# A change to a kernel

A Trainium2 kernel in raw Bass. Each change is traced through the code before it is run; then its result is given, and at the end why.

## The inputs

From the reference program:

~~~python
kernel_name = 'mk_decoder_postln_d1_seqx_r8_22f5be'
~~~

The reference program's inputs, by name, type and shape:

~~~text
x: float32 [4, 256, 256]
ctx_1024: float32 [4, 64, 128]
L0_attn_ln_in_w: float32 [256]
L0_attn_in_proj_w: float32 [1024, 256]
L0_attn_conv_w: float32 [512, 4]
L0_attn_conv_b: float32 [512]
L0_attn_x_proj_w: float32 [160, 512]
L0_attn_dt_ln_w: float32 [128]
L0_attn_b_ln_w: float32 [16]
L0_attn_c_ln_w: float32 [16]
L0_attn_dt_proj_w: float32 [512, 128]
L0_attn_dt_proj_b: float32 [512]
L0_attn_A_log: float32 [512, 16]
L0_attn_D_param: float32 [512]
L0_attn_out_proj_w: float32 [256, 512]
L0_attn_ln_ff_w: float32 [256]
L0_attn_router_w: float32 [8, 256]
L0_attn_w1: float32 [8, 704, 256]
L0_attn_w3: float32 [8, 704, 256]
L0_attn_w2: float32 [8, 256, 704]
L0_xattn_Wq: float32 [256, 2048]
L0_xattn_Wk: float32 [128, 2048]
L0_xattn_Wv: float32 [128, 2048]
L0_xattn_Wo: float32 [2048, 256]
L0_xattn_gq: float32 [128]
L0_xattn_gk: float32 [128]
L0_ffn_w_gate: float32 [704, 256]
L0_ffn_w_up: float32 [704, 256]
L0_ffn_w_down: float32 [256, 704]
L0_ffn_up_reorder_index: int32 [256]
L0_ffn_down_reorder_index: int32 [704]
~~~

## The kernel

This version passes the check below. Parts that the changes do not touch are left out, as marked.

~~~python
from contextlib import ExitStack
import numpy as np
import concourse.bass as bass
from concourse import mybir
F32, BF16 = mybir.dt.float32, mybir.dt.bfloat16
I32, U32 = mybir.dt.int32, mybir.dt.uint32
ALU, ACT, AX = mybir.AluOpType, mybir.ActivationFunctionType, mybir.AxisListType
P = 128
BATCH, SEQ, D = 4, 256, 256
T = BATCH * SEQ
TILES = T // P
HALF_TILES = TILES // 2
# ... lines 13 to 18 left out
E, FF = 8, 704
FCH = -(-FF // P)
# ... lines 21 to 45 left out
def build(nc, inp, out):
    with ExitStack() as ctx:
# ... lines 48 to 52 left out
        def view(at_kb, shape, dt=F32, rows=P):
            size = int(np.prod(shape)) * (2 if dt == BF16 else 4)
            assert at_kb * 1024 + size <= ARENA_KB * 1024 and size % 4 == 0
            at = int(at_kb * 256)
            v = arena[0:rows, at:at + size // 4]
            if dt != F32:
                v = v.bitcast(dt)
            dims = ["a", "b", "c"][:len(shape)]
            if len(shape) > 1:
                v = v.rearrange(f"p ({' '.join(dims)}) -> p {' '.join(dims)}", **dict(zip(dims[1:], shape[1:])))
            return v
# ... lines 64 to 78 left out
        xpad = view(0, [CI, BATCH, SEQ + TAPS - 1])
        u, rv = view(0, [2, T]), view(8, [2, T])
        w_in, hT, conv = view(16.5, [KD, 2 * DI]), view(24.5, [KD, T]), view(32.5, [2, T])
        zsT, xc, dt = view(40.5, [TILES, DI]), view(56.5, [CI, T]), view(72.5, [CI, T])
        dtx, dtxT, ym = view(16.5, [CI, T]), view(88.5, [TILES, DI]), view(88.5, [TILES, DI])
        ymT = [view(40.5, [CI, HALF]), view(48.5, [CI, HALF])]
        xdb, junk = view(163, [TILES, XP]), view(168, [TILES, XP])
        sdtx, h = [view(0, [HALF_TILES, DI]), view(155, [HALF_TILES, DI])], view(8, [2, T])
        c_bc = view(104.5, [C_BUFS, HALF])
        dtnT, c_rows = view(173, [T]), view(177, [T], rows=NS)
        hC, dA = view(130.5, [2, T]), view(138.5, [2, T])
        squares = [view(at, [T]) for at in (119.5, 123.5, 130.5, 134.5)]
        xn = view(130.5, [TILES, D])
        w_x, w_dt, w_out, w_outT = view(146.5, [CI, XP]), view(149, [DI]), view(34.5, [CI, DE]), view(155, [KD, DI])
        w_moe = [view(163, [MOE_W]), view(16.5, [MOE_W])]
        res, hn = view(0, [TILES, D]), view(8, [TILES, D])
        row_in, xT, hid = view(56.5, [D]), view(57.5, [KD, P]), view(58.5, [FCH, P])
        act_g3, y_row = view(61.5, [3, 2 * P]), view(64.5, [D])
        at_pos, at_tile = view(104.5, [PICKS, P], BF16), view(108.5, [PICKS, 3, COLS], BF16)
        y_got = [view(163, [TILES, D]), view(171, [TILES, D])]
        w_router = sb("w_router", [P, KD, E])
        w_route = sb("w_route", [P, KD, E])
        x_logit = sb("x_logit", [P, TILES, E])
        x_rms = sb("x_rms", [P, TILES])
        logit = sb("logit", [P, TILES, E])
        prob = sb("prob", [P, TILES, E])
        best = sb("best", [P, TILES, 8])
        best_at = sb("best_at", [P, TILES, 8], U32)
        best_f = sb("best_f", [P, TILES, 2])
        picked = sb("picked", [P, 2, TILES, E])
        both = sb("both", [P, E, TILES], BF16)
        up_to = sb("up_to", [P, E, TILES], BF16)
        same_e = sb("same_e", [P, E, TILES])
        iota_e = sb("iota_e", [P, E])
        place = sb("place", [P, TILES, E])
        stat = sb("stat", [P, 4, TILES])
        count = sb("count", [P, 4, E])
        count_i = sb("count_i", [P, E], I32)
        iota_tile = sb("iota_tile", [P, COLS])
        iota_pos = sb("iota_pos", [P, P], BF16)
        iota_i = sb("iota_i", [P, 2, TILES])
        after_p = sb("after_p", [P, 1])
        ones16 = sb("ones16", [P, P], BF16)
        bounds = sb("bounds", [P, E + 1], I32)
        slot = sb("slot", [P, PICKS], I32)
        slot_part = sb("slot_part", [P, 2, PICKS], I32)
        slot_f = sb("slot_f", [P, 2, PICKS])
        row_of = sb("row_of", [P, COLS], U32)
        result_of = sb("result_of", [P, COLS], U32)
        pos_of = sb("pos_of", [P, COLS])
        row_now = sb("row_now", [P, 1], U32)
        result_now = sb("result_now", [P, 1], U32)
        bn = sb("bn", [P, TILES, 6])
        mv = sb("mv", [P, TILES, 2])
        ctxT = view(127.5, [KVT])
        vw = view(90.5, [PAIRS, BATCH, D])
        w_v, vT, w_o = view(119.5, [HEADS * DH]), view(131, [HEADS, KVT]), view(147, [HEADS, D])
        w_k, k_raw, k_sq = view(40.5, [HEADS * DH]), view(131, [2, HEADS * DH]), view(48.5, [2, 2, HALF])
        kT = view(147, [HEADS, KVT])
        w_qT, w_q = view(0, [HEADS, D]), view(16.5, [KD, HEADS * DH])
        qk = [view(40.5, [BATCH, HEADS, KV]), view(123, [BATCH, HEADS, KV])]
        x1T, x_now, q_junk = view(147, [KD, T]), view(155, [2, KD, P]), view(157, [2, HALF])
        shift, soft, pT = view(163, [2, HEADS, KV]), view(171, [2, HEADS, KV]), view(0, [2, PAIRS, P])
        gqk = sb("gqk", [P, 1])
        k_ms = sb("k_ms", [P, 2 * HEADS])
        k_rs = sb("k_rs", [P, 2 * HEADS])
        top = sb("top", [P, 2, HEADS])
        q_ms = sb("q_ms", [P, 2, HEADS])
        q_rs = sb("q_rs", [P, 2, HEADS])
        total_e = sb("total_e", [P, 2, HEADS])
        up_row, down_row = view(96, [D]), view(97, [FF])
        up_equal, down_equal = view(104.5, [KD, D]), view(106.5, [FCH, FF])
        down_diag, up_diag = view(90, [FCH, P]), view(93, [KD, P])
        up_mask, down_mask = sb("up_mask", [P, D]), view(96, [FPAD])
        w_raw = [view(72.5, [FCH, D]), view(78.5, [FCH, D]), view(84.5, [KD, FF])]
        w_size = [view(66.5, [FCH * D]), view(66.5, [FCH * D]), view(90, [KD * FF])]
        w_fp8 = [view(34.5, [FCH, D], BF16), view(37.5, [FCH, D], BF16), view(181, [KD, FPAD], BF16)]
        w_fp8T = [view(73.5, [KD, FPAD], BF16), view(76.5, [KD, FPAD], BF16), view(84.5, [FCH, D], BF16)]
        diag = [view(87.5, [FCH, P]), view(66.5, [FCH, P]), view(69.5, [KD, P])]
        scale_rows = [view(56.5, [FPAD]), view(59.5, [FPAD]), view(62.5, [D])]
# ... lines 159 to 167 stand in the diff
        tile_bn = sb("tile_bn", [P, 2, 6])
        tile_var = sb("tile_var", [P, 2])
        tile_rs = sb("tile_rs", [P, 2])
        tile_scale = sb("tile_scale", [P, 2])
        tile_inv = sb("tile_inv", [P, 2])
        iota_p = sb("iota_p", [P, FCH])
        gather_at = sb("gather_at", [P, FCH], I32)
        w_max = sb("w_max", [P, 3, FCH])
        w_inv = sb("w_inv", [P, 3, FCH])
        w_scale = sb("w_scale", [P, 3, FCH])
        xmax = sb("xmax", [P, TILES])
        xinv = sb("xinv", [P, TILES])
        xscale = sb("xscale", [P, TILES])
        tmax = sb("tmax", [P, 1])
        tinv = sb("tinv", [P, 1])
        tscale = sb("tscale", [P, 2])
        ident16 = sb("ident16", [P, P], BF16)
        c_dram = nc.dram_tensor("c_dram", (NS, T), F32).ap()
        hn_rows = nc.dram_tensor("hn_rows", (1 + T, D), F32).ap()
        moe_out = nc.dram_tensor("moe_out", (1 + 2 * T, D), F32).ap()
        ps = ctx.enter_context(nc.psum_tensor("ps", [P, 8, HALF], F32))
        names = """ld_x ld_small ld_win ld_proj consts pads sumsq1 ms_ready rstd
            xn hs_psum hsT in_psum in_out conv_acc conv_out xproj_psum xdb_sb xdbn
            dtn_psum bc_psum dtn_sb dt_psum dt_act softplus square_ready factor_taken a_exp a_ready c_scaled c_stored b_scaled
            ld_c0 ld_c1 ld_c2 ld_c3 rows_float compared indexed dtx_done dtxT_psum dtxT_done xcd_done sdtx_ready da_ready dbx_ready
            scan_done hc_done y_summed ym_done ymT_psum ymT_done out_psum dve_chain ld_cols tables zero_set res_done sumsq3 hn_done hn_stored
            win_scaled routing routing_psum ld_out logit_sub y_free marked route_psum
            routed index_set ld_rows ld_w0 ld_w1 gathered0
            gathered1 xT_psum xT_done gu_psum gate_act hid_done y_psum y_ready y_stored x1_sum waited
            bn3 eps3 rstd_x1 x1_done ld_v ld_o ld_k ld_qT ld_q kv_psum kv_out k_squared
            k_ms k_normed x1T_psum x1T_done x_now_ready q_psum q_squared q_eps q_rstd s_psum s_taken
            s_shifted s_exp s_soft pT_psum pT_done attn_psum attn_taken eps4 rstd_x2 ld_idx ld_down gathered_w0
            gathered_w1 iota_done counted spread_psum spread_done quantised wT_psum wT_done x_quant xT8_psum xT8_done
# ... lines 201 to 206 stand in the diff
        FP8_TURNS = {4: 2, 5: 0, 7: 1}
        K_AT, KT_AT, QK_AT = 3 * PAIRS, 4 * PAIRS, 5 * PAIRS
        QUARTERS = range(4)
        K_TURNS, KT_TURNS, NORM_TURNS = {3 + q: q for q in QUARTERS}, {6: 0, 7: 1}, {4 + q: q for q in QUARTERS}
        @block.sync
        def _(sp):
            def load(dst, src, signal):
                sp.dma_start(dst, src).then_inc(s[signal], 16)
            load(x[:, :, :], inp["x"].rearrange("b s d -> (b s) d").rearrange("(i p) d -> p i d", p=P), "ld_x")
            load(w_in[:, :, :], inp["w_in"], "ld_win")
            load(cols[:, :], inp["cols"], "ld_cols")
            load(gather_at[:, :], inp["down_at"], "ld_idx")
            load(up_row.bitcast(I32), inp["up_index"].partition_broadcast(P), "ld_idx")
            load(down_row.bitcast(I32), inp["down_index"].partition_broadcast(P), "ld_idx")
            load(c_ln[:, :], inp["c_ln"], "ld_small")
            load(b_ln_row[:, :], inp["b_ln"].partition_broadcast(P), "ld_small")
            load(lane[:, :, :], inp["lane"], "ld_small")
            load(w_x[:, :, :], inp["w_x"], "ld_proj")
            load(w_dt[:, :], inp["w_dt"], "ld_proj")
            load(w_raw[2], inp["w_down"], "ld_down")
            load(w_router[:, :, :], inp["w_router"], "ld_small")
            load(w_outT[:, :, :], inp["w_outT"], "ld_proj")
            sp.wait_ge(s["zero_set"], 1)
            load(hn_rows[0:1, :], zero[:, :], "hn_stored")
            sp.wait_ge(s["conv_out"], CI)
            load(w_out[:, :, 0:D], inp["w_out"], "ld_out")
            def load_weights(e):
                sp.dma_start(w_moe[e % 2], inp["w_moe"][e]).then_inc(s[f"ld_w{e % 2}"], 16)
            def load_c_row(m):
                half, n = divmod(m, NS)
                load(c_bc[:, m % C_BUFS, :], c_dram[n:n + 1, half * HALF:(half + 1) * HALF].partition_broadcast(P), f"ld_c{m % C_BUFS}")
            sp.wait_ge(s["c_scaled"], 1)
            sp.dma_start(c_dram, c_rows).then_inc(s["c_stored"], 16)
            sp.wait_ge(s["c_stored"], 16)
            for m in range(C_BUFS):
                load_c_row(m)
            sp.wait_ge(s["dt_psum"], 2 * CI)
            sp.wait_ge(s["b_scaled"], 2)
            load_weights(0)
            sp.wait_ge(s["softplus"], CI)
            load(ctxT, inp["ctxT"], "ld_v")
            load(w_v, inp["w_v"], "ld_v")
            sp.wait_ge(s["dtxT_psum"], 2 * CI)
            load_weights(1)
            for m in range(C_BUFS, 2 * NS):
                sp.wait_ge(s["hc_done"], 2 * (m - C_BUFS) + 2)
                load_c_row(m)
            for half in range(2):
                tiles = slice(half * HALF_TILES, (half + 1) * HALF_TILES)
                sp.wait_ge(s["hn_done"], (half + 1) * HALF_TILES)
                sp.dma_start(hn_rows[1 + half * HALF:1 + (half + 1) * HALF, :].rearrange("(i p) d -> p i d", p=P), hn[:, tiles, :]).then_inc(s["hn_stored"], 16)
            sp.wait_ge(s["xT_psum"], 2)
            load(w_k, inp["w_k"], "ld_k")
            sp.wait_ge(s["hn_stored"], 48)
            load(w_qT, inp["w_qT"], "ld_qT")
            sp.wait_ge(s["routed"], 1)
            for e in range(1, E - 1):
                done = sp.value_load(bounds[0:1, e:e + 1], min_val=1, max_val=OUT_TILES)
                sp.wait_ge(s["y_ready"], done + 1)
                load_weights(e + 1)
            total = sp.value_load(bounds[0:1, E:E + 1], min_val=E, max_val=OUT_TILES)
            sp.wait_ge(s["y_stored"], total * 16)
            for half in range(2):
                for k in range(2):
                    at = 1 + k * T + half * HALF
                    load(y_got[k][:, half * HALF_TILES:(half + 1) * HALF_TILES, :], moe_out[at:at + HALF, :].rearrange("(i p) d -> p i d", p=P), f"gathered{half}")
            load(w_q, inp["w_q"], "ld_q")
            o = out.rearrange("b s d -> (b s) d").rearrange("(i p) d -> p i d", p=P)
            for half in range(2):
                tiles = slice(half * TILES // 2, (half + 1) * TILES // 2)
                sp.wait_ge(s["out_done"], (half + 1) * TILES // 2)
                sp.dma_start(o[:, tiles, :], x[:, tiles, :]).then_inc(s["stored"], 16)
            sp.wait_ge(s["stored"], 32)
        @block.gpsimd
        def _(pool):
            pool.memset(ident[:, :], 0.0).then_inc(s["pads"], 1)
            pool.wait_ge(s["pads"], 1)
            pool.affine_select(out=ident[:, :], in_=ident[:, :], compare_op=ALU.not_equal, fill=1.0, base=0,
                               pattern=[[-1, P]], channel_multiplier=1).then_inc(s["consts"], 1)
            pool.memset(zero[:, :], 0.0).then_inc(s["zero_set"], 1)
# ... lines 287 to 417 left out
            pool.memset(t_fp8[:, FF:], 0.0).then_inc(s["iota_done"], 1)
            with pool.Fori(0, TILES // 2) as turn:
                for j in range(2):
# ... lines 421 to 424 left out
                    pool.tensor_tensor(prod, gate_s[:, j, :], up_s[:, j, :], ALU.mult).then_inc(s["prod_done"], 1)
# ... lines 426 to 428 left out
        def _(act):
# ... lines 430 to 629 left out
            def scale_row(i):
                act.wait_ge(s["t_scaled"], i + 1)
                nc.scalar.activation(t_in, prod, ACT.Identity, scale=tinv[:, 0:1]).then_inc(s["t_in_ready"], 1)
                act.wait_ge(s["t_in_ready"], i + 2)
                nc.scalar.activation(t_size, t_in, ACT.Abs, scale=ROUND_AT).then_inc(s["t_size_ready"], 1)
# ... lines 635 to 651 left out
        def _(dve):
# ... lines 653 to 694 left out
            def quantise(m, parts=range(6)):
                mask, chunks, width = ((up_mask[:, :], FCH, D), (up_mask[:, :], FCH, D), (down_mask[:, 0:FF], KD, FF))[m]
# ... lines 697 to 716 left out
                if 5 in parts:
                    link(nc.vector.tensor_tensor(w_fp8[m][:, :, 0:width], size, w, ALU.subtract))
                    if m == 2:
                        link(nc.vector.memset(w_fp8[m][:, :, FF:], 0.0))
# ... lines 721 to 1006 left out
            in_two = lambda v: v[:, 0:FF].rearrange("p (a b) -> p a b", a=2)
# ... lines 1008 to 1010 left out
            def take_gate_and_up(i, j):
                dve.wait_ge(s["ff_psum"], i + 1)
                nc.vector.tensor_tensor(in_two(gate_s[:, j, :]), ps[:, 0:2, 0:FF // 2], in_two(scale_rows[0]), ALU.mult).then_inc(s["ff_in"], 1)
                nc.vector.scalar_tensor_tensor(in_two(up_s[:, j, :]), ps[:, 2:4, 0:FF // 2], xscale[:, bass.ds(i, 1)], in_two(scale_rows[1]),
                                               ALU.mult, ALU.mult).then_inc(s["ff_read"], 1)
            def hidden(i, j):
                dve.wait_ge(s["prod_done"], i + 1)
                link_ff(nc.vector.tensor_reduce(tmax[:, :], prod, axis=AX.X, op=ALU.max, apply_absolute_value=True), i, 1)
                link_ff(nc.vector.tensor_scalar(tscale[:, j:j + 1], tmax[:, :], 1.0 / FP8_MAX, None, ALU.mult), i, 2)
                nc.vector.reciprocal(tinv[:, :], tscale[:, j:j + 1]).then_inc(s["t_scaled"], 1)
            def round_hidden(i):
                dve.wait_ge(s["t_size_ready"], i + 1)
                nc.vector.scalar_tensor_tensor(t_in, t_size, LEAST_ADDED, t_in, ALU.max, ALU.add).then_inc(s["ff_chain"], 1)
            def keep_rounded(i):
                dve.wait_ge(s["ff_chain"], 3 * i + 3)
                dve.wait_ge(s["t_psum"], i + 1)
                nc.vector.scalar_tensor_tensor(t_fp8[:, 0:FF], t_size, LEAST_ADDED, t_in, ALU.max, ALU.subtract).then_inc(s["t_done"], 1)
            def scale_result(i, j):
                dve.wait_ge(s["y2_psum"], i + 2)
                dve.wait_ge(s["y2_read"], i + 1)
                nc.vector.scalar_tensor_tensor(y_s, ps[:, 5, 0:D], tscale[:, j:j + 1], scale_rows[2], ALU.mult, ALU.mult).then_inc(s["y_scaled"], 1)
            def add_result(i):
                dve.wait_ge(s["y_scaled"], i + 1)
                nc.vector.tensor_tensor(x[:, bass.ds(i, 1), :], x[:, bass.ds(i, 1), :], y_s.unsqueeze(1), ALU.add).then_inc(s["y2_read"], 1)
# ... lines 1035 to 1072 left out
        def _(pe):
# ... lines 1074 to 1415 left out
            def gate_and_up(i):
                pe.wait_ge(s["ff_read"], i + 1)
                for m in range(2):
                    for part in range(2):
                        for k in range(KD):
                            ins = nc.tensor.matmul(ps[:, 2 * m + part, 0:FF // 2], qxT[:, k, bass.ts(i, P)], w_fp8T[m][:, k, part * FF // 2:(part + 1) * FF // 2],
# ... lines 1422 to 1445 left out
def kernel(**inputs):
# ... lines 1447 to 1459 left out
    for e in range(E):
        for k, name in enumerate(("w1", "w3")):
            at = k * KD * FPAD
            w_moe[e, :, at:at + KD * FPAD].reshape(P, KD, FPAD)[:, :, :FF] = chunked(a(name)[e].T)
        w2 = np.zeros((FPAD, D), np.float32)
        w2[:FF] = a("w2")[e].T
# ... lines 1466 to 1468 left out
    down_at[:FF] = down
# ... lines 1470 to 1489 left out
~~~

## The check

Each version is built for the chip and then run in the instruction-level simulator with its race detector on. The run must end, and the outputs must be finite and agree with the reference within bounds. A version can fail by a data race, a semaphore race, a deadlock, NaN or inf, wrong values, a read of memory that it has not written, or a refusal by the build. The simulator fills memory that was never written with NaN and refuses most reads of bytes that still belong to an earlier tile.

## Change 1, to the kernel above

~~~diff
--- before.py
+++ after.py
@@ -159,9 +159,8 @@
         x_in, x_size = view(66.5, [2, D]), view(68.5, [2, D])
         qx, qxT = view(32.5, [TILES, D], BF16), view(36.5, [KD, T], BF16)
         gate_s, up_s = view(0, [2, FF]), view(6, [2, FF])
-        prod, t_in, t_size = view(12, [FF]), view(15, [FF]), view(18, [FF])
+        prod, t_in = view(12, [FF]), view(15, [FF])
         t_fp8, t_fp8T = view(21, [FPAD], BF16), view(23, [FCH, P], BF16)
-        y_s = view(25, [D])
         up_col = sb("up_col", [P, KD])
         down_col = sb("down_col", [P, FCH])
         down_one = sb("down_one", [P, FCH])
@@ -201,6 +200,8 @@
             ff_psum ff_read ff_gate ff_in t_scaled t_in_ready t_size_ready x2_stats x2_chain prod_done t_done t_psum
             tT_done y2_psum y2_read y_scaled attn_chain ff_chain bn5 eps5 rstd_out out_done stored""".split()
         s = {n: sem(n) for n in names}
+        tail = ps[:, 6:8, :].rearrange("p a b -> p (a b)")
+        t_size, y_s = tail[:, 0:FF], tail[:, FF:FF + D]
         block = ctx.enter_context(nc.Block())
         HID_BUFS = 3
         VW_STEPS = {0: 6, 1: 4, 2: 4, 3: 2}
~~~

### Trace

1. The diff, hunk by hunk.
 - Hunk 1a: `t_size` leaves `view(18, [FF])`; `prod` (12 KB) and `t_in` (15 KB) stay in the SBUF arena.
 - Hunk 1b: `y_s = view(25, [D])` is removed.
 - Hunk 2: `tail` flattens `ps[:, 6:8, :]`; `t_size` is columns 0:704, `y_s` is columns 704:960. No semaphore, wait or increment changes.

2. Layout. T = 1024. The arena offsets fit HALF = 512, so a row of `ps` is 512 fp32 = 2048 bytes, one bank. `tail` has 1024 columns and 704 + 256 = 960 fits. `t_size` takes all of bank 6 and columns 0 to 191 of bank 7. `y_s` takes columns 192 to 447 of bank 7. The bytes are disjoint, but both tensors occupy bank 7 on all four quadrants. The two banks are adjacent, so the flattening is one contiguous run. SBUF use only falls.

3. Is each operand legal?
 - `activation(t_size, t_in, ACT.Abs, scale=ROUND_AT)`: ScalarE writes 704 fp32 to PSUM, a 4-byte dtype, within its free-size limit.
 - `round_hidden`: `t_size` is in PSUM, `t_in` in SBUF; one PSUM tensor input.
 - `keep_rounded`: `t_size` in PSUM, `t_in` in SBUF, output `t_fp8` in SBUF.
 - `scale_result`: inputs `ps[:, 5, 0:D]` and SBUF `scale_rows[2]`, output fp32 in PSUM.
 - `add_result`: `x` in SBUF, `y_s` in PSUM.
 No instruction has two PSUM tensor inputs. The printed GpSimd multiply touches `prod`, `gate_s`, `up_s`, all SBUF. Legality closes.

4. Is anything read before it is written? Round i: Abs writes all 704 columns, then `t_size_ready` reaches i+1 before `round_hidden(i)` reads. `scale_result` writes all 256 columns of `y_s`, and `add_result(i)` waits `y_scaled` ≥ i+1. Both are covered by name and by bytes.

5. Do other banks collide? The gate and up matmuls write `ps[:, 2 * m + part, 0:FF // 2]`, banks 0 to 3; the second product uses bank 5. The bank of the hidden transpose, and the last users of banks 6 and 7 before this loop, are in lines left out. No finding rests on them.

6. Is the byte order of `t_size` still kept? `round_hidden` and `keep_rounded` for i come earlier on VectorE than the hidden chain for i+1, whose `reciprocal` raises `t_scaled` to i+2; ScalarE waits for that. For bytes alone, the old waits serve as before.

7. Does anything keep ScalarE off bank 7 while VectorE works on `y_s`? ScalarE's Abs for row i starts after `act.wait_ge(s["t_in_ready"], i + 2)`, which descends from `t_scaled` ≥ i+1, raised by `hidden(i)`. VectorE next meets ScalarE in `round_hidden(i)`, at `t_size_ready` ≥ i+1. Between these two points VectorE is free to run other instructions.
 `scale_result` waits only for `y2_psum` and `y2_read`; `add_result` waits only for `y_scaled`. Neither names `t_size_ready`, and `scale_row` waits for neither `y_scaled` nor `y2_read`. Nothing direct separates the writers; their place in VectorE's stream could.

8. Where do they stand in that stream? The calling loop, lines 1035 to 1072, is left out. Printed evidence: `tscale` has two columns, written by `hidden(i, j)` and read by `scale_result(i, j)`. One column would do if result i were always scaled before `hidden(i+1)`. The split into `hidden`, `round_hidden` and `keep_rounded` also leaves gaps for work on another row.
 Trial with that overlap: `hidden(1)` raises `t_scaled` to 2; ScalarE starts row 1 and its Abs writes banks 6 and 7; VectorE meanwhile runs `scale_result(0)`, writing bank 7 columns 192 to 447, or `add_result(0)`, reading them. In a middle trip, row 4's Abs meets row 3's result; at the last, row 7's meets row 6's. The same pair recurs each time.

9. Do disjoint columns save it? The Trainium skill's PSUM page says ScalarE and VectorE on the same bank and quadrant at once collide even at disjoint columns, reads included, with no arbitration. As SBUF views these tensors shared no bank, so the overlap was harmless there. The remaining escape is an unseen serial loop that finishes `add_result(i)` before `hidden(i+1)`; the double `tscale` speaks against it.

10. Weighing. Operands, sizes and first writes close. The open fault is bank 7, shared between ScalarE's Abs on the next row and VectorE's `y_s` write for the previous row, with no wait between them. No wait was added, so a deadlock has no new source, and the values would be unchanged were there no collision. The forecast is a PSUM bank conflict reported as a race, subject to the hidden call order.

Verdict before the run: it fails with a data race (chance of passing: 19 in 100).

### Result

The version failed with a data race.

~~~text
PsumBankConflict: PSUM bank conflict (core 0): DVE WRITE(ps) and the earlier Activation WRITE(ps) both use PSUM bank 7, partitions 0-31, and nothing orders them: the earlier instruction is Activation instruction #643 and engine DVE is only synchronized with Activation instructions through #641.
Prior Instruction I-2511 : ACT Activation wait:S[t_in_ready]>=R[Activation_tmp_2508] out=[dt.float32@ps_set+3072:[[4096, 128], [1, 704]]] in=[dt.float32@arena_set+3840:[[47872, 128], [1, 704]], 0, 1048576, 0] func=ActivationFunctionType.Abs  update:S[t_size_ready]++1
Current Instruction I-4163 : DVE TensorScalarPtr wait:S[y2_read]>=R[DVE_tmp_4140] out=[dt.float32@ps_set+3776:[[4096, 128], [1, 256]]] in=[dt.float32@ps_set+2560:[[4096, 128], [1, 256]], dt.float32@tscale_set:[[2, 128], [1, 1]], dt.float32@arena_set+16000:[[47872, 128], [1, 256]]] op0=AluOpType.mult reverse0=False op1=AluOpType.mult reverse1=False apply_transpose=False is_tensor_scalar_addr=False is_scalar_tensor_tensor=True is_tensor_tensor_scan=False negate_second_output=False  update:S[y_scaled]++1
~~~

## Trying a fix

Steps 7 to 9 found this fault. The DVE write of `y_s` at offset 3776, which is 7 × 512 + 192, belongs to `scale_result`; the earlier Activation #643 is the Abs, whose 704 columns from 3072 run into bank 7. Activation is known only through #641.

~~~diff
--- before.py
+++ after.py
@@ -202,5 +202,5 @@
         s = {n: sem(n) for n in names}
         tail = ps[:, 6:8, :].rearrange("p a b -> p (a b)")
-        t_size, y_s = tail[:, 0:FF], tail[:, FF:FF + D]
+        t_size, y_s = tail[:, 0:FF], ps[:, 5, D:2 * D]
         block = ctx.enter_context(nc.Block())
         HID_BUFS = 3
~~~

Bank 7 is left to `t_size`, and `y_s` takes columns 256 to 511 of bank 5, beside the product VectorE already reads; both stay in PSUM. The new risk is TensorE writing the next product while `add_result` reads `y_s`. Its wait is left out, but likely names `y2_read`, which `add_result` raises. A wait on `y_scaled` instead, or another hidden user of banks 5 to 7, could fail. Chance of passing: 73 in 100.

The patched version passed the check.

The pass confirms that, with `y_s` in bank 5, the detector finds no conflict; the patched version was not run on a chip. The patch cures the fault, adds no wait, keeps the overlap with the next row's Abs, and leaves both tensors in PSUM. That TensorE's wait names `y2_read` was the forecast's guess at a left-out line: the pass shows enough order around bank 5, not which wait gives it.

## Why change 1 failed

The deciding rule is the Trainium skill's PSUM page's: two engines on one bank and quadrant at once collide even at disjoint columns, without arbitration, and the simulator's check asks for an order between them. Before the change both tensors were SBUF views, where disjoint bytes suffice for these two engines' accesses. A chip would be harmed if the two accesses overlapped in time.

The trace in hindsight. The forecast before the run of the change was right, by the real cause. Steps 7 and 8 and the collision rule in step 9 decided it, and they hold. Step 9 is wrong to call a serial loop the only remaining escape: `scale_result(i)` and `add_result(i)` placed after `round_hidden(i+1)` and before `hidden(i+2)` would also be ordered, by `t_size_ready` against the Abs of row i+1 and by `t_scaled` against the next one, and the two columns of `tscale` do not speak against that. Step 8 rested on the left-out calling loop and inferred the overlap from the two columns of `tscale`; the message settles that doubt, since it finds the two writes unordered. As for the `add_result` read that the trace also listed, no run tested it alone. Step 5's open question about other users of banks 6 and 7 is answered only so far that the patched version, which keeps `t_size` there, passes.

To carry over. When SBUF scratch tensors written by different engines move into PSUM, work out each one's banks, including any spill past 512 fp32 columns. Then check that waits, directly or through a chain, order every two accesses by different engines among TensorE, ScalarE and VectorE that share a bank and quadrant, even at disjoint columns.
